# A change to a kernel

A Trainium2 kernel in Tile for eight cores. Each change is traced through the code before it is run; then its result is given, and at the end why.

## The inputs

From the reference program:

~~~python
kernel_name = 'mk_xattn_ffn_d1_seqx_r4_acd5a2'
~~~

The reference program's inputs, by name, type and shape, before any split over the cores:

~~~text
x: bfloat16 [16, 256, 256]
ctx_1024: bfloat16 [16, 256, 256]
L0_xattn_Wq: bfloat16 [256, 256]
L0_xattn_Wk: bfloat16 [256, 256]
L0_xattn_Wv: bfloat16 [256, 256]
L0_xattn_Wo: bfloat16 [256, 256]
L0_ffn_gate_w: bfloat16 [2, 256]
L0_ffn_w1: bfloat16 [2, 256, 1024]
L0_ffn_b1: bfloat16 [2, 1024]
L0_ffn_w2: bfloat16 [2, 1024, 256]
L0_ffn_b2: bfloat16 [2, 256]
L0_ffn_sw1: bfloat16 [256, 1024]
L0_ffn_sb1: bfloat16 [1024]
L0_ffn_sw2: bfloat16 [1024, 256]
L0_ffn_sb2: bfloat16 [256]
~~~

## The kernel

This version passes the check below.

~~~python
from contextlib import ExitStack
from concourse import mybir
from concourse.masks import make_identity
BF = mybir.dt.bfloat16
F32 = mybir.dt.float32
I32 = mybir.dt.int32
ALU = mybir.AluOpType
ACTF = mybir.ActivationFunctionType
AX = mybir.AxisListType
ET = mybir.EngineType
H = 16
SAFE = 80.0**2 / 16.0
def input_shard_spec():
    c = ("core_a", "core_b", "hbm")
    return {"x": (c, None, None), "ctx_1024": (c, None, None)}
def kernel(tc, ins, outs):
    nc = tc.nc
    x, ctx, out = ins["x"], ins["ctx_1024"], outs[0]
    Wq, Wk, Wv, Wo = (ins["L0_xattn_W" + c] for c in "qkvo")
    V = nc.vector
    S = nc.scalar
    P = nc.gpsimd
    T = nc.tensor
    with (
        tc.sbuf_pool(name="const", bufs=1) as cp,
        tc.sbuf_pool(name="work", bufs=2) as wp,
        tc.sbuf_pool(name="pt", bufs=10) as ptp,
        tc.psum_pool(name="ps", bufs=2) as ps,
        tc.psum_pool(name="pv", bufs=2) as pvp,
        ExitStack() as phase,
    ):
        pools = {}
        xs = cp.tile([128, 2, 2, 256], BF, name="xs")
        cs = cp.tile([128, 2, 2, 256], BF, name="cs")
        wn = [cp.tile([128, 2, 256], BF, name=f"wn{i}") for i in range(4)]
        def ld(eng, dst, src):
            eng.dma_start(out=dst, in_=src)
        def wld(eng, i, w):
            ld(eng, wn[i][:], w.rearrange("(k p) d -> p k d", p=128))
        def xld(b):
            ld(nc.sync, xs[:, b], x[b].rearrange("(p s) d -> p s d", s=2))
        def cld(b):
            ld(nc.sync, cs[:, b], ctx[b].rearrange("(k p) d -> p k d", k=2))
        wld(nc.sync, 1, Wq)
        wld(nc.scalar, 0, Wk)
        xld(0)
        cld(0)
        xld(1)
        wld(nc.sync, 2, Wv)
        cld(1)
        wld(nc.sync, 3, Wo)
        rows = cp.tile([28, 128], BF, name="rows")
        b2 = cp.tile([3, 256], BF, name="b2")
        ld(nc.sync, rows[0:16, :], ins["L0_ffn_b1"].rearrange("e (j p) -> (e j) p", p=128))
        ld(nc.sync, rows[16:24, :], ins["L0_ffn_sb1"].rearrange("(j p) -> j p", p=128))
        ld(nc.sync, rows[24:28, :], ins["L0_ffn_gate_w"].rearrange("e (k p) -> (e k) p", p=128))
        ld(nc.sync, b2[0:2, :], ins["L0_ffn_b2"][:, :])
        ld(nc.sync, b2[2:3, :], ins["L0_ffn_sb2"].rearrange("(o d) -> o d", o=1))
        w1 = [cp.tile([128, 2, 1024], BF, name=f"w1_{e}") for e in range(3)]
        w2 = [cp.tile([128, 8, 256], BF, name=f"w2_{e}") for e in range(3)]
        for e in (2, 1, 0):
            src = ins["L0_ffn_sw1"] if e == 2 else ins["L0_ffn_w1"][e]
            ld(nc.sync, w1[e][:], src.rearrange("(k p) h -> p k h", p=128))
        for e in (2, 1, 0):
            src = ins["L0_ffn_sw2"] if e == 2 else ins["L0_ffn_w2"][e]
            ld(nc.sync, w2[e][:], src.rearrange("(j p) d -> p j d", p=128))
        ident = cp.tile([128, 128], BF, name="ident")
        warm = cp.tile([128, 256], BF, name="warm")
        mhalf = cp.tile([128, 2], F32, name="mhalf")
        mult = cp.tile([128, 1], F32, name="mult")
        ones = cp.tile([3, 128], BF, name="ones")
        vbd = [cp.tile([128, 2, H, 34], BF, name=f"vbd{b}") for b in range(2)]
        meo = cp.tile([128, 2], F32, name="meo")
        hind = cp.tile([128, 8], BF, name="hind")
        dia3 = cp.tile([128, 128], BF, name="dia3")
        hindw = cp.tile([128, 2, 8], BF, name="hindw")
        ones128 = cp.tile([128, 1], BF, name="ones128")
        wT = [cp.tile([128, 2, 256], BF, name=f"wT{i}") for i in range(4)]
        x1 = [cp.tile([128, 2, 256], F32, name=f"x1_{b}") for b in range(2)]
        x1b = [cp.tile([128, 2, 256], F32, name=f"x1b_{b}") for b in range(2)]
        ys = [[cp.tile([128, 256], BF, name=f"ys{b}{s}") for s in range(2)] for b in range(2)]
        every = [[cp.tile([128, 8, 256], BF, name=f"every{b}{s}") for s in range(2)] for b in range(2)]
        qT = [[cp.tile([128, 2, 256], BF, name=f"qT{b}{e}") for e in range(2)] for b in range(2)]
        kT = [[cp.tile([128, 2, 256], BF, name=f"kT{b}{e}") for e in range(2)] for b in range(2)]
        cT = [cp.tile([128, 2, 256], BF, name=f"cT{b}") for b in range(2)]
        xT = [cp.tile([128, 2, 256], BF, name=f"xT{b}") for b in range(2)]
        hT = [cp.tile([128, 24, 256], BF, name=f"hT{b}") for b in range(2)]
        ac = [cp.tile([128, 2, 4, 256], BF, name=f"ac{b}") for b in range(2)]
        bias = cp.tile([128, 28], F32, name="bias")
        behind = cp.tile([1, 8], BF, name="behind")
        gd = cp.tile([128, 2], F32, name="gd")
        gw = cp.tile([128, 2, 128], BF, name="gw")
        b2bc = cp.tile([128, 256], F32, name="b2bc")
        def mm(dt=F32):
            return ps.tile([128, 512 if dt == F32 else 1024], dt, tag="mm", name="mm")
        def pvt(dt=F32):
            return pvp.tile([128, 512 if dt == F32 else 1024], dt, tag="pv", name="pv")
        def sct(dt=F32):
            return pools["at"].tile([128, 2, 512 if dt == F32 else 1024], dt, tag="sc", name="sc")
        def acopy(out, in_):
            S.activation(out=out, in_=in_, func=ACTF.Copy)
        def vcopy(out, in_):
            V.tensor_copy(out=out, in_=in_)
        def two(t):
            return t.rearrange("p (k f) -> p k f", k=2)
        def weight_T(i, copy, pt):
            pt = two(pt[:, 0:512])
            for ik in range(2):
                for ok in range(2):
                    T.transpose(pt[:, ik, ok * 128 : ok * 128 + 128], wn[i][:, ok, ik * 128 : ik * 128 + 128], ident[:])
            copy(out=wT[i][:], in_=pt)
        def token_T(src, o, copy, pt):
            pt = two(pt[:, 0:512])
            for s in range(2):
                for k in range(2):
                    T.transpose(pt[:, k, s * 128 : s * 128 + 128], src[:, s, k * 128 : k * 128 + 128], ident[:])
            copy(out=o[:], in_=pt)
        def ln_sums(src):
            st = wp.tile([128, 2, 6], F32, name="st")
            for s in range(2):
                V.bn_stats(out=st[:, s], in_=src[:, s])
            return st
        def ln_rstd(st):
            mv = wp.tile([128, 2, 2], F32, name="mv")
            rs = wp.tile([128, 2], F32, name="rs")
            for s in range(2):
                V.bn_aggr(out=mv[:, s], in_=st[:, s])
            V.tensor_scalar(out=rs[:], in0=mv[:, :, 1], scalar1=1e-5, scalar2=None, op0=ALU.add)
            P.tensor_tensor(out=rs[:], in0=rs[:], in1=mhalf[:], op=ALU.pow)
            return mv, rs
        def ln_stats(src):
            return ln_rstd(ln_sums(src))
        def ln_apply(src, mv, rs):
            xn = wp.tile([128, 2, 256], BF, name="xn")
            for s in range(2):
                V.tensor_scalar(
                    out=xn[:, s], in0=src[:, s], scalar1=mv[:, s, 0:1], scalar2=rs[:, s : s + 1],
                    op0=ALU.subtract, op1=ALU.mult,
                )
            return xn
        def proj_T(p, w, src, ot):
            for k in range(2):
                T.matmul(p, lhsT=wT[w][:, k, ot * 128 : ot * 128 + 128], rhs=src[:, k], start=k == 0, stop=k == 1)
        def k_odd(b, p, ot):
            S.activation(out=kT[b][1][:, ot], in_=p, func=ACTF.Copy, scale=meo[:, 1:2])
        def k_even(b, p, ot):
            S.activation(out=kT[b][0][:, ot], in_=p, func=ACTF.Copy, scale=meo[:, 0:1])
        def key_bounds(b, squares, pn):
            for ot in range(2):
                for s in range(2):
                    for i, sq in enumerate(squares[ot]):
                        T.matmul(
                            pn[:, ot, s], lhsT=sq[:, s * 128 : s * 128 + 128], rhs=hindw[:, ot],
                            start=i == 0, stop=i == len(squares[ot]) - 1,
                        )
            bad = cp.tile([128, 32], BF, name=f"bad{b}")
            V.tensor_scalar(
                out=bad[:], in0=pn.rearrange("p o s h -> p (o s h)"), scalar1=SAFE, scalar2=None, op0=ALU.is_gt
            )
            return bad
        def count_unsafe(b, bad, pf):
            T.matmul(pf[0:1, 0:32], lhsT=ones128[:], rhs=bad[:], start=True, stop=True)
            count = cp.tile([1, 1], I32, name=f"count{b}")
            with nc.allow_low_precision("whole numbers up to 128"):
                V.tensor_reduce(out=count[:], in_=pf[0:1, 0:32], axis=AX.X, op=ALU.max)
            return count
        def load_count(count):
            return nc.values_load(
                count[0:1, 0:1], engines=[ET.PE, ET.DVE], min_val=0, max_val=128,
                skip_runtime_bounds_check_because="a count of 128 tokens",
            )
        def values_mm(b, p):
            for s in range(2):
                for k in range(2):
                    T.matmul(p[:, s], lhsT=cT[b][:, k, s * 128 : s * 128 + 128], rhs=wT[2][:, k], start=k == 0, stop=k == 1)
        def values(b, p, copy):
            vs = wp.tile([128, 2, 256], BF, name="vs")
            copy(vs[:], p)
            return vs
        def place_values(b, vs):
            for c in range(2):
                pr_ = slice(64 * c, 64 * c + 64)
                P.tensor_copy(
                    out=vbd[b][pr_, :, :, 17 * c : 17 * c + 16], in_=vs[pr_].rearrange("p s (h d) -> p s h d", d=16)
                )
        def unit(n):
            return n // 4, n // 2 % 2, n % 2
        def qk(n, qs, ks):
            ot, e, w = unit(n)
            sc = sct()
            for kt in range(2):
                for i in range(2):
                    r = slice(32 * (2 * w + i), 32 * (2 * w + i) + 32)
                    T.matmul(
                        sc[:, i, kt * 256 : kt * 256 + 256],
                        lhsT=ks[e][r, ot, kt * 128 : kt * 128 + 128], rhs=qs[e][r, ot], start=True, stop=True,
                    )
            return sc
        def ex(sc, p, scale):
            S.activation(out=p[:].rearrange("p i k q -> p i (k q)"), in_=sc[:], func=ACTF.Exp, scale=scale)
        def ptile():
            return ptp.tile([128, 2, 2, 256], BF, name="p")
        def pv(b, units, pts, between):
            os, rrs = [], []
            for n in units:
                ot, e, w = unit(n)
                o = pvt()
                os.append(o)
                for i in range(2):
                    for s in range(2):
                        for kt in range(2):
                            f = 34 * (4 * i + 2 * s + kt)
                            T.matmul(
                                o[:, f : f + 34], lhsT=pts[n][:, i, kt, s * 128 : s * 128 + 128],
                                rhs=vbd[b][:, kt, 8 * ot + 4 * w + 2 * i + e], start=True, stop=True,
                            )
            between()
            for o in os:
                rr = wp.tile([128, 16], F32, name="rr")
                rrs.append(rr)
                V.reciprocal(out=rr[:], in_=o[:, 0:272].rearrange("p (n f) -> p n f", f=17)[:, :, 16])
            for n, o, rr in zip(units, os, rrs):
                ot, e, w = unit(n)
                V.tensor_tensor(
                    out=ac[b][:, :, :, 128 * ot + 64 * w : 128 * ot + 64 * w + 64].rearrange(
                        "p s c (i e d) -> p e i (s c) d", i=2, e=2
                    )[:, e],
                    in0=o[:, 0:272].rearrange("p (i m f) -> p i m f", i=2, f=17)[:, :, :, 0:16],
                    in1=rr[:].rearrange("p (i m o) -> p i m o", i=2, o=1).to_broadcast([128, 2, 8, 16]),
                    op=ALU.mult,
                )
        def shift_by_max(b):
            ind = cp.tile([128, 256], BF, name=f"ind{b}")
            mng = cp.tile([128, 2, 128], BF, name=f"mng{b}")
            rowc = cp.tile([128, 4], F32, name=f"rowc{b}")
            idc = ident[:].rearrange("p (g u d) -> p g u d", g=4, u=2)
            iv = ind[:].rearrange("p (c q) -> p c q", c=4)
            for e in range(2):
                V.memset(ind[:], 0.0)
                for c in range(4):
                    V.tensor_reduce(out=rowc[:, c : c + 1], in_=idc[:, :, 1 - e, c], axis=AX.X, op=ALU.add)
                    V.tensor_scalar(out=iv[:, c], in0=iv[:, c], scalar1=rowc[:, c : c + 1], scalar2=None, op0=ALU.add)
                V.tensor_scalar(out=qT[b][e][:], in0=qT[b][e][:], scalar1=meo[:, e : e + 1], scalar2=None, op0=ALU.mult)
                for s in range(2):
                    for ot in range(2):
                        V.memset(mng[:, ot], 0.0)
                        for g in range(4):
                            r = slice(32 * g, 32 * g + 32)
                            pm = mm()
                            T.matmul(
                                pm[:, 0:256], lhsT=qT[b][e][r, ot, s * 128 : s * 128 + 128], rhs=kT[b][e][r, ot],
                                start=True, stop=True,
                            )
                            c0 = 32 * g + 16 * (1 - e)
                            V.tensor_reduce(
                                out=mng[:, ot, c0 : c0 + 4],
                                in_=pm[:, 0:256].rearrange("p (c q) -> p c q", c=4),
                                axis=AX.X, op=ALU.max, negate=True,
                            )
                    for ot in range(2):
                        pmt = mm(BF)
                        T.transpose(pmt[:, 0:128], mng[:, ot], ident[:])
                        qs = qT[b][e][:, ot, s * 128 : s * 128 + 128]
                        V.tensor_tensor(out=qs, in0=qs, in1=pmt[:, 0:128], op=ALU.add)
                for ot in range(2):
                    V.tensor_tensor(out=kT[b][e][:, ot], in0=kT[b][e][:, ot], in1=ind[:], op=ALU.add)
        def out_proj(b, aT, po):
            for s in range(2):
                for k in range(2):
                    T.matmul(po[:, s], lhsT=aT[:, k, s * 128 : s * 128 + 128], rhs=wT[3][:, k], start=k == 0, stop=False)
                T.matmul(po[:, s], lhsT=ident[:], rhs=xs[:, b, s], start=False, stop=True)
        def gate_split(xT):
            pg = mm()
            for k in range(2):
                T.matmul(pg[:, 0:256], lhsT=gw[:, k], rhs=xT[:, k], start=k == 0, stop=k == 1)
            xe = wp.tile([128, 2, 2, 256], BF, name="xe")
            for k in range(2):
                V.scalar_tensor_tensor(out=xe[:, 1, k], in0=pg[:, 0:256], scalar=0.0, in1=xT[:, k], op0=ALU.is_gt, op1=ALU.mult)
            P.tensor_tensor(out=xe[:, 0], in0=xT[:], in1=xe[:, 1], op=ALU.subtract)
            return [xe[:, 0], xe[:, 1], xT]
        JS = list(range(16, 24)) + list(range(8, 16)) + list(range(0, 8))
        def hidden(b, j, xx, ph, on_act):
            e = j // 8
            for k in range(2):
                T.matmul(ph, lhsT=w1[e][:, k, (j % 8) * 128 : (j % 8) * 128 + 128], rhs=xx[:, k], start=k == 0, stop=k == 1)
            if on_act:
                S.activation(out=hT[b][:, j], in_=ph, func=ACTF.Relu, bias=bias[:, j : j + 1])
            else:
                V.tensor_scalar(out=hT[b][:, j], in0=ph, scalar1=bias[:, j : j + 1], scalar2=0.0, op0=ALU.add, op1=ALU.max)
        def ff(part):
            if part == 2:
                return pvt()[:, 0:256]
            return pools["ff"].tile([128, 512], F32, tag=f"ff{part}", name=f"ff{part}", bufs=2)[:, 0:256]
        def hidden_n(b, n, xx, ph=None):
            j = JS[n]
            if ph is None:
                ph = ff((0, 2, 1)[n % 3] if b or n > 15 else (1, 1, 0, 0)[n % 4])
            hidden(b, j, xx[j // 8], ph, n % 2 == 0 if b else n > 0 and (n < 14 or n % 3 != 2))
        def ffn_out(b, s):
            py = ff(1)
            for n, j in enumerate(JS):
                T.matmul(py, lhsT=hT[b][:, j, s * 128 : s * 128 + 128], rhs=w2[j // 8][:, j % 8], start=n == 0, stop=n == 23)
            V.tensor_tensor(out=ys[b][s][:], in0=py, in1=x1b[b][:, s], op=ALU.add)
        def after(b):
            st = {}
            def a0():
                st["aT"] = wp.tile([128, 2, 256], BF, name="aT")
                half(0, vcopy if b == 0 else acopy)
            def half(ot, copy=vcopy):
                pa = mm()[:, 0:256]
                for s in range(2):
                    for c in range(4):
                        T.matmul(
                            pa[:, s * 128 : s * 128 + 128], lhsT=ac[b][:, s, c, ot * 128 : ot * 128 + 128],
                            rhs=(dia3 if c == 3 else ident)[:], start=c == 0, stop=c == 3,
                        )
                copy(out=st["aT"][:, ot], in_=pa)
            def a1():
                half(1)
            def a2():
                st["po"] = two(mm()[:])
                out_proj(b, st["aT"], st["po"])
                st["sums"] = ln_sums(st["po"])
            def a3():
                st["ln"] = ln_rstd(st["sums"])
            def a4():
                st["xn"] = ln_apply(st["po"], *st["ln"])
            def a4b():
                acopy(x1[b][:], st["po"])
            def a4c():
                P.tensor_tensor(
                    out=x1b[b][:], in0=x1[b][:],
                    in1=b2bc[:].rearrange("p (o d) -> p o d", o=1).to_broadcast([128, 2, 256]), op=ALU.add,
                )
            def a5():
                st["x2T"] = wp.tile([128, 2, 256], BF, name="x2T")
                token_T(st["xn"], st["x2T"], vcopy if b == 0 else acopy, mm(BF)[:])
            def a6():
                st["xx"] = gate_split(st["x2T"])
            return st, [a0, a1, a2, a3, a4, a4b, a5, a6, a4c]
        ev = [e[:] for es in every for e in es]
        with (
            tc.collective(replica_groups=[list(range(8))], shared_outs=ev, sems=4) as cc,
            tc.manual_schedule(engines={ET.PE, ET.Activation, ET.DVE, ET.Pool}),
        ):
            pools["at"] = phase.enter_context(tc.psum_pool(name="at", bufs=2))
            V.memset(warm[:], 0.0)
            make_identity(nc, ident[:])
            P.memset(mhalf[:], -0.5)
            wps = sct()
            def pad(n):
                for _ in range(n):
                    T.matmul(wps[:, 0, 0:256], lhsT=warm[:, 0:128], rhs=warm[:], start=True, stop=True)
            pad(11)
            for r in range(4):
                V.memset(mult[32 * r : 32 * r + 32, :], float(r + 1))
            V.memset(ones[:], 1.0)
            V.memset(ones128[:], 1.0)
            V.memset(vbd[0][:], 0.0)
            for b in range(2):
                if b == 1:
                    P.memset(vbd[1][:], 0.0)
                for c in range(2):
                    (V if b == 0 else P).memset(vbd[b][64 * c : 64 * c + 64, :, :, 17 * c + 16 : 17 * c + 17], 1.0)
            P.tensor_scalar(out=dia3[:], in0=ident[:], scalar1=mult[:], scalar2=None, op0=ALU.mult)
            idv = ident[:].rearrange("p (g e d) -> p e g d", g=4, e=2)
            for e in range(2):
                V.tensor_reduce(out=meo[:, e : e + 1], in_=idv[:, e], axis=AX.XY, op=ALU.add)
            with nc.allow_low_precision("sums of zeros and one 1"):
                V.tensor_reduce(out=hind[:], in_=ident[:].rearrange("p (h d) -> p h d", d=16), axis=AX.X, op=ALU.add)
            ln0 = ln_stats(xs[:, 0])
            weight_T(1, acopy, mm(BF)[:])
            weight_T(0, acopy, mm(BF)[:])
            token_T(cs[:, 0], cT[0], vcopy, pvt(BF)[:])
            gr = two(pvt()[:, 0:256])
            for ot in range(2):
                for k in range(2):
                    w = wT[1][:, k, ot * 128 : ot * 128 + 128]
                    T.matmul(gr[:, ot], lhsT=w, rhs=w, start=k == 0, stop=k == 1)
            sums1 = ln_sums(xs[:, 1])
            gab = cp.tile([128, 2, 128], BF, name="gab")
            S.activation(out=gab[:], in_=gr, func=ACTF.Abs)
            pad(1)
            pk = [mm(), mm()]
            k2 = [wp.tile([128, 256], BF, name="k2") for _ in range(2)]
            for ot in range(2):
                proj_T(pk[ot][:, 0:256], 0, cT[0], ot)
                S.activation(out=k2[ot][:], in_=pk[ot][:, 0:256], func=ACTF.Square)
            ph = pvt()[:, 0:16].rearrange("p (o h) -> p o h", o=2)
            for ot in range(2):
                T.matmul(ph[:, ot], lhsT=gab[:, ot], rhs=hind[:], start=True, stop=True)
            xn = ln_apply(xs[:, 0], *ln0)
            k_odd(0, pk[0][:, 0:256], 0)
            k_even(0, pk[0][:, 0:256], 0)
            hb = hind[:].rearrange("p (o h) -> p o h", o=1).to_broadcast([128, 2, 8])
            V.tensor_tensor(out=hindw[:], in0=ph, in1=hb, op=ALU.mult)
            ln1 = ln_rstd(sums1)
            w2p = sct(BF)
            weight_T(2, lambda out, in_: None, w2p[:, 0])
            token_T(cs[:, 1], cT[1], lambda out, in_: None, w2p[:, 1])
            acopy(wT[2][:], two(w2p[:, 0, 0:512]))
            x0p = pvt(BF)[:]
            token_T(xn, xT[0], lambda out, in_: None, x0p)
            bad0 = key_bounds(0, [[k2[0][:]], [k2[1][:]]], pvt()[:, 0:32].rearrange("p (o s h) -> p o s h", o=2, s=2))
            V.tensor_copy(out=xT[0][:], in_=two(x0p[:, 0:512]))
            pad(2)
            count0 = count_unsafe(0, bad0, pvt())
            V.tensor_scalar(out=kT[0][0][:, 1], in0=pk[1][:, 0:256], scalar1=meo[:, 0:1], scalar2=None, op0=ALU.mult)
            pad(1)
            vcopy(cT[1][:], two(w2p[:, 1, 0:512]))
            pq = pvt()[:, 0:256]
            proj_T(pq, 1, xT[0], 0)
            acopy(qT[0][0][:, 0], pq)
            pq = pvt()[:, 0:256]
            proj_T(pq, 1, xT[0], 1)
            acopy(qT[0][0][:, 1], pq)
            k_odd(0, pk[1][:, 0:256], 1)
            for ot in range(2):
                P.tensor_copy(out=qT[0][1][:, ot], in_=qT[0][0][:, ot])
            v0p = two(sct()[:, 0])
            values_mm(0, v0p)
            unsafe = load_count(count0)
            with tc.If(unsafe > 0):
                shift_by_max(0)
            pend = {}
            st = {}
            def start_unit(b, n):
                pend[b, n] = ptile()
                ex(qk(n, qT[b], kT[b]), pend[b, n], 0.25)
            def R(b, *units, between=lambda: None):
                return lambda: pv(b, units, {n: pend[b, n] for n in units}, between)
            place_values(0, values(0, v0p, vcopy))
            xn1 = ln_apply(xs[:, 1], *ln1)
            def f_k1():
                pk = two(mm()[:])
                for ot in range(2):
                    proj_T(pk[:, ot], 0, cT[1], ot)
                st["k1"] = wp.tile([128, 2, 256], BF, name="k1")
                vcopy(st["k1"][:], pk)
            def f_k1e():
                k1 = st["k1"]
                st["sq"] = wp.tile([128, 2, 256], BF, name="k21")
                P.tensor_tensor(out=st["sq"][:], in0=k1[:], in1=k1[:], op=ALU.mult)
                for e in range(2):
                    P.tensor_tensor(
                        out=kT[1][e][:], in0=k1[:],
                        in1=meo[:, e : e + 1].rearrange("p (k o) -> p k o", o=1).to_broadcast([128, 2, 256]), op=ALU.mult,
                    )
            def f_x1():
                token_T(xn1, xT[1], vcopy, mm(BF)[:])
            def f_q1():
                pq = two(mm()[:])
                for ot in range(2):
                    proj_T(pq[:, ot], 1, xT[1], ot)
                st["pq"] = pq
            def f_q1e():
                V.tensor_copy(out=qT[1][0][:], in_=st["pq"])
                P.tensor_copy(out=qT[1][1][:], in_=qT[1][0][:])
            def f_v1():
                p = two(mm()[:])
                values_mm(1, p)
                place_values(1, values(1, p, acopy))
            def f_const():
                m = pvt()
                T.matmul(m[:, 0:28], lhsT=rows[:], rhs=ident[0:28, 0:28], start=True, stop=True)
                V.tensor_copy(out=bias[:], in_=m[:, 0:28])
                V.tensor_tensor(out=gd[:], in0=bias[:, 26:28], in1=bias[:, 24:26], op=ALU.subtract)
                P.tensor_copy(out=gw[:], in_=gd[:].rearrange("p (k o) -> p k o", o=1).to_broadcast([128, 2, 128]))
            def f_b2():
                m = mm()[:, 0:256]
                T.matmul(m, lhsT=ones[:], rhs=b2[:], start=True, stop=True)
                acopy(b2bc[:], m)
            def f_norm():
                pn = mm()[:, 0:32].rearrange("p (o s h) -> p o s h", o=2, s=2)
                st["bad1"] = key_bounds(1, [[st["sq"][:, ot]] for ot in range(2)], pn)
            def f_wo():
                weight_T(3, vcopy, mm(BF)[:])
            def f_flag():
                st["count1"] = count_unsafe(1, st["bad1"], mm())
            def f_if():
                with tc.If(load_count(st["count1"]) > 0):
                    shift_by_max(1)
            s0, steps0 = after(0)
            s1, steps1 = after(1)
            def f_pad(n):
                p = mm()
                for _ in range(n):
                    T.matmul(p[:, 0:256], lhsT=warm[:, 0:128], rhs=warm[:], start=True, stop=True)
            def fill(n):
                return lambda: f_pad(n)
            def U(n):
                return lambda: start_unit(n // 8, n % 8)
            half0, half1, wo0, rstd0, ln0_, x1c0, x2t0, gate0, x1b0 = steps0
            def Hn(*units):
                def run():
                    for n in units:
                        hidden_n(0, n, s0["xx"] if n > 7 else [None, None, s0["x2T"]])
                return run
            def to_ff():
                phase.close()
                pools["ff"] = phase.enter_context(tc.psum_pool(name="ff", bufs=2, reuse_waits="tile"))
                ff(0), ff(1)
            order = (
                U(0), f_k1, U(1), f_x1, f_const, f_k1e, U(2), R(0, 0), f_wo, U(3), f_q1, f_q1e,
                U(4), R(0, 1), fill(2), f_norm, U(5), R(0, 2), f_flag, U(6), R(0, 3), fill(3), U(7), R(0, 4, between=f_if), f_v1,
                R(0, 5), U(8), R(0, 6), fill(2), R(0, 7), U(9), half0, fill(1), half1, U(10),
                wo0, U(11), R(1, 0, between=rstd0), U(12), fill(3), U(13), fill(3), ln0_, U(14), fill(1), x2t0,
                R(1, 1), x1c0, U(15), to_ff, R(1, 2), Hn(0, 1), gate0, Hn(2, 3), R(1, 3),
                Hn(4, 5), R(1, 4), Hn(6, 7), R(1, 5), Hn(8, 9), R(1, 6), steps1[0], Hn(10, 11), R(1, 7), f_b2, x1b0, Hn(12, 13),
            )
            for f in order:
                f()
            def send(b, s):
                cc.remote_dma_broadcast_einops(every[b][s][:], ys[b][s][:], remote_sem=cc.sems[2 * b + s], repeat="R p f -> S p R f")
            n = 14
            for f, k in zip(steps1[1:5], (1, 3, 3, 2)):
                for _ in range(k):
                    hidden_n(0, n, s0["xx"])
                    n += 1
                f()
            for n in range(n, 24):
                hidden_n(0, n, s0["xx"])
            ffn_out(0, 0)
            send(0, 0)
            steps1[5]()
            steps1[8]()
            steps1[6]()
            ffn_out(0, 1)
            send(0, 1)
            steps1[7]()
            for n in range(24):
                hidden_n(1, n, s1["xx"])
            for s in range(2):
                ffn_out(1, s)
                send(1, s)
            for b in range(2):
                for s in range(2):
                    cc.wait_inc(cc.sems[2 * b + s], 16, acquire=[every[b][s][:]])
        ov = out.rearrange("(r b) (p s) d -> b s p r d", b=2, s=2)
        for b in range(2):
            for s in range(2):
                eng = nc.scalar if (b, s) == (1, 0) else nc.sync
                if (b, s) == (1, 0):
                    eng.dma_start(out=behind[:], in_=ys[1][1][0:1, 0:8])
                eng.dma_start(out=ov[b, s], in_=every[b][s][:])
~~~

## The check

Each version is built for the chip and then run in the instruction-level simulator with its race detector on. The run must end, and the outputs must be finite and agree with the reference within bounds. A version can fail by a data race, a semaphore race, a deadlock, NaN or inf, wrong values, a read of memory that it has not written, or a refusal by the build. The simulator fills memory that was never written with NaN and refuses most reads of bytes that still belong to an earlier tile. Tile gives a tile its slot at its first write; tiles of one tag take their slots in the order in which the code first writes them, while other ready work may be reordered; a deadlock over slots is found when the kernel is built.

## Change 1, to the kernel above

~~~diff
--- before.py
+++ after.py
@@ -118,7 +118,7 @@
         def ln_sums(src):
             st = wp.tile([128, 2, 6], F32, name="st")
             for s in range(2):
-                V.bn_stats(out=st[:, s], in_=src[:, s])
+                V.bn_stats(out=st[:, s], in_=src[s])
             return st
         def ln_rstd(st):
             mv = wp.tile([128, 2, 2], F32, name="mv")
@@ -134,7 +134,7 @@
             xn = wp.tile([128, 2, 256], BF, name="xn")
             for s in range(2):
                 V.tensor_scalar(
-                    out=xn[:, s], in0=src[:, s], scalar1=mv[:, s, 0:1], scalar2=rs[:, s : s + 1],
+                    out=xn[:, s], in0=src[s], scalar1=mv[:, s, 0:1], scalar2=rs[:, s : s + 1],
                     op0=ALU.subtract, op1=ALU.mult,
                 )
             return xn
@@ -267,8 +267,8 @@
         def out_proj(b, aT, po):
             for s in range(2):
                 for k in range(2):
-                    T.matmul(po[:, s], lhsT=aT[:, k, s * 128 : s * 128 + 128], rhs=wT[3][:, k], start=k == 0, stop=False)
-                T.matmul(po[:, s], lhsT=ident[:], rhs=xs[:, b, s], start=False, stop=True)
+                    T.matmul(po[s], lhsT=aT[:, k, s * 128 : s * 128 + 128], rhs=wT[3][:, k], start=k == 0, stop=False)
+                T.matmul(po[s], lhsT=ident[:], rhs=xs[:, b, s], start=False, stop=True)
         def gate_split(xT):
             pg = mm()
             for k in range(2):
@@ -318,7 +318,12 @@
             def a1():
                 half(1)
             def a2():
-                st["po"] = two(mm()[:])
+                if b == 0:
+                    st["po"] = [mm()[:, 0:256], mm()[:, 0:256]]
+                else:
+                    p = two(mm()[:])
+                    st["po"] = [p[:, 0], p[:, 1]]
+                    st["both"] = p
                 out_proj(b, st["aT"], st["po"])
                 st["sums"] = ln_sums(st["po"])
             def a3():
@@ -326,7 +331,11 @@
             def a4():
                 st["xn"] = ln_apply(st["po"], *st["ln"])
             def a4b():
-                acopy(x1[b][:], st["po"])
+                if b == 0:
+                    for s in range(2):
+                        acopy(x1[b][:, s], st["po"][s])
+                else:
+                    acopy(x1[b][:], st["both"])
             def a4c():
                 P.tensor_tensor(
                     out=x1b[b][:], in0=x1[b][:],
@@ -334,7 +343,7 @@
                 )
             def a5():
                 st["x2T"] = wp.tile([128, 2, 256], BF, name="x2T")
-                token_T(st["xn"], st["x2T"], vcopy if b == 0 else acopy, mm(BF)[:])
+                token_T(st["xn"], st["x2T"], vcopy if b == 0 else acopy, (pvt if b == 0 else mm)(BF)[:])
             def a6():
                 st["xx"] = gate_split(st["x2T"])
             return st, [a0, a1, a2, a3, a4, a4b, a5, a6, a4c]
@@ -368,7 +377,7 @@
                 V.tensor_reduce(out=meo[:, e : e + 1], in_=idv[:, e], axis=AX.XY, op=ALU.add)
             with nc.allow_low_precision("sums of zeros and one 1"):
                 V.tensor_reduce(out=hind[:], in_=ident[:].rearrange("p (h d) -> p h d", d=16), axis=AX.X, op=ALU.add)
-            ln0 = ln_stats(xs[:, 0])
+            ln0 = ln_stats([xs[:, 0, 0], xs[:, 0, 1]])
             weight_T(1, acopy, mm(BF)[:])
             weight_T(0, acopy, mm(BF)[:])
             token_T(cs[:, 0], cT[0], vcopy, pvt(BF)[:])
@@ -377,7 +386,7 @@
                 for k in range(2):
                     w = wT[1][:, k, ot * 128 : ot * 128 + 128]
                     T.matmul(gr[:, ot], lhsT=w, rhs=w, start=k == 0, stop=k == 1)
-            sums1 = ln_sums(xs[:, 1])
+            sums1 = ln_sums([xs[:, 1, 0], xs[:, 1, 1]])
             gab = cp.tile([128, 2, 128], BF, name="gab")
             S.activation(out=gab[:], in_=gr, func=ACTF.Abs)
             pad(1)
@@ -389,7 +398,7 @@
             ph = pvt()[:, 0:16].rearrange("p (o h) -> p o h", o=2)
             for ot in range(2):
                 T.matmul(ph[:, ot], lhsT=gab[:, ot], rhs=hind[:], start=True, stop=True)
-            xn = ln_apply(xs[:, 0], *ln0)
+            xn = ln_apply([xs[:, 0, 0], xs[:, 0, 1]], *ln0)
             k_odd(0, pk[0][:, 0:256], 0)
             k_even(0, pk[0][:, 0:256], 0)
             hb = hind[:].rearrange("p (o h) -> p o h", o=1).to_broadcast([128, 2, 8])
@@ -430,7 +439,7 @@
             def R(b, *units, between=lambda: None):
                 return lambda: pv(b, units, {n: pend[b, n] for n in units}, between)
             place_values(0, values(0, v0p, vcopy))
-            xn1 = ln_apply(xs[:, 1], *ln1)
+            xn1 = ln_apply([xs[:, 1, 0], xs[:, 1, 1]], *ln1)
             def f_k1():
                 pk = two(mm()[:])
                 for ot in range(2):
@@ -502,9 +511,9 @@
                 ff(0), ff(1)
             order = (
                 U(0), f_k1, U(1), f_x1, f_const, f_k1e, U(2), R(0, 0), f_wo, U(3), f_q1, f_q1e,
-                U(4), R(0, 1), fill(2), f_norm, U(5), R(0, 2), f_flag, U(6), R(0, 3), fill(3), U(7), R(0, 4, between=f_if), f_v1,
-                R(0, 5), U(8), R(0, 6), fill(2), R(0, 7), U(9), half0, fill(1), half1, U(10),
-                wo0, U(11), R(1, 0, between=rstd0), U(12), fill(3), U(13), fill(3), ln0_, U(14), fill(1), x2t0,
+                U(4), R(0, 1), fill(2), f_norm, U(5), R(0, 2), f_flag, U(6), R(0, 3), fill(3), U(7), R(0, 4, between=f_if), R(0, 5),
+                R(0, 6), U(8), R(0, 7), half0, f_v1, fill(1), half1, U(9),
+                wo0, U(10), U(11), R(1, 0, between=rstd0), U(12), fill(3), U(13), fill(3), ln0_, U(14), fill(1), x2t0,
                 R(1, 1), x1c0, U(15), to_ff, R(1, 2), Hn(0, 1), gate0, Hn(2, 3), R(1, 3),
                 Hn(4, 5), R(1, 4), Hn(6, 7), R(1, 5), Hn(8, 9), R(1, 6), steps1[0], Hn(10, 11), R(1, 7), f_b2, x1b0, Hn(12, 13),
             )
~~~

### Trace

1. The diff, in order.
- `ln_sums`: reads `src[s]` instead of `src[:, s]`.
- `ln_apply`: the same change on `in0`.
- `out_proj`: writes `po[s]` instead of `po[:, s]`.
- `a2`: for b == 0, takes two tiles of tag `mm` (pool `ps`, `bufs=2`). For b == 1, takes one tile plus `st["both"]`.
- `a4b`: for b == 0, two ACT copies into `x1[0][:, s]`. For b == 1, one copy from `both`.
- `a5`: for b == 0, the transposes go to a `pv` tile instead of an `mm` tile.
- Call sites of `ln_stats`, `ln_sums` and `ln_apply` on `xs`: now pass lists of two [128, 256] views.
- `order`: R(0,6) moves before U(8); `f_v1` moves after `half0`; U(9) and U(10) move later; `fill(2)` and one `fill(1)` go away.

2. Operands of the list form. `xs` is [128, 2, 2, 256], so `xs[:, 0, 0]` is [128, 256], exactly what `xs[:, 0][:, 0]` was. `ln0`, `sums1`, `xn` and `xn1` are the four users on `xs`, and all four are converted. The other users are `a2` and `a4`, which pass `st["po"]`, a list in both branches. No caller is left with a bare tile, which would have indexed partitions. The shapes agree.

3. `out_proj`, b == 0. `po[0]` is `mm()[:, 0:256]`, 1024 bytes at the start of one bank, and `po[1]` is the same in a second bank. Each group opens with `start=k == 0` and ends on the identity matmul with `stop=True`. Before, both halves shared one bank, with the s=0 group finished before the s=1 group opened. With two banks no clear of written-bits can reach the other half. For b == 1 the views `p[:, 0]` and `p[:, 1]` equal the old `po[:, s]`. Values are sound on both paths.

4. `a4b`, b == 0: `acopy(x1[b][:, s], st["po"][s])` fills both halves of `x1[0]` before `x1b0` (a4c) reads them. For b == 1, `st["both"]` is set in `a2` before `a4b` looks it up. No missing name.

5. `a5`, b == 0: `(pvt if b == 0 else mm)(BF)[:]` is 1024 bf16, one 2 KiB bank, and `token_T` uses the first 512 columns. At `x2t0`, R(1,0) has already been issued in full, and its `pv` tile is last read by its `tensor_tensor`, earlier on DVE. R(1,1) takes its `pv` tile afterwards. Two `pv` slots are enough here.

6. Slots of `p` (pool `pt`, `bufs=10`). U(0) to U(7) take eight, and before U(8) R(0,0) to R(0,6) have been issued. U(8) to U(15) need eight more, with batch 0 entirely read by R(0,7), before U(9). The count stays under ten.

7. `f_v1` moved: does `vbd[1]` get its values before R(1,0)? `f_v1` comes right after `half0`, before `wo0` and R(1,0); `place_values(1, ...)` is issued on Pool there and Tile orders the read behind it. `cT[1]` and `wT[2]` were written long before. Its `mm` tile is read by the `acopy` inside `values`, so it comes free without later work. This move is harmless.

8. `mm` slots around `wo0`. `half0`, `f_v1`, `fill(1)` and `half1` each use one tile whose readers are issued at once (or none, for the fill). Then `wo0` runs `[mm()[:, 0:256], mm()[:, 0:256]]`, and `out_proj` first writes both. Question: when are these two slots released? The readers of both are `bn_stats` in `a2`, `tensor_scalar` in `ln0_` (a4), and the two `acopy` calls in `x1c0` (a4b). The last of these is `x1c0`, so from `wo0` to `x1c0` no `mm` slot is free.

9. Does anything between them ask for tag `mm`? The new order reads `wo0, U(10), U(11), R(1, 0, between=rstd0), U(12), fill(3), U(13), fill(3), ln0_, U(14), fill(1), x2t0, R(1, 1), x1c0`. U uses `sct()`, R uses `pvt()`, `x2t0` now uses `pvt`. But `fill(n)` calls `f_pad`, whose body is `p = mm()` followed by matmuls into `p[:, 0:256]`. That is a third `mm` tile against two slots, at three places.

10. Before the change this span held only one `mm` tile, so the fills and `x2t0` took turns in the other slot. That slot is now `po[1]`.

11. Can the first `fill(3)` be satisfied some other way? Its first matmul on PE needs the release of `po[0]` or `po[1]`, hence the `x1c0` copy on ACT. The region is under `tc.manual_schedule(engines={ET.PE, ET.Activation, ET.DVE, ET.Pool})`, which by its name and engine set keeps the written order on those engines; its body is not printed. On ACT, the Exp of U(13) and of U(14) stand before the `x1c0` copies. Exp of U(13) needs the `qk` matmuls of U(13), which stand after `fill(3)` on PE. So PE waits on ACT for the copy, and ACT waits on PE for the scores: a cycle.

12. A second arm closes too: `po[s]` must also be read by `ln0_` on DVE, but the release needs all accessors, so `x1c0` alone already keeps it. A reordering that hoists the `x1c0` copies and `ln0_` ahead of the fills, or one that lets the `qk` matmuls of U(13) and U(14) pass the fills on PE, could break the cycle, and the manual order on PE, ACT and DVE stands against it.

13. b == 1 takes one `mm` tile in `a2`. Between `steps1[2]` and `steps1[5]` only `hidden_n` runs, with `ff`/`pvt` tiles. `steps1[6]` takes its `mm` after the copy. No fault there.

14. Weighing: values, shapes, banks and the moved `f_v1` all hold. The one fault is the slot demand of three live `mm` tiles with `bufs=2`, and it is independent of data and timing. It is met while the kernel is built, since a deadlock over slots is found then. The forecast is a deadlock at the first `fill(3)` after `wo0`.

Verdict before the run: it deadlocks (chance of passing: 4 in 100).

### Result

The version deadlocked.

~~~text
concourse.bass_interp.DeadlockException: Deadlock detected!
Tile mm_972 (needed by I-973, InstMatmult from kernel.py::497) is waiting for a slot of tag 'mm' (without tag= or offset=, a tile's tag is its name) of pool 'ps' (bufs=2); all of that tag's slots are held by mm_922, mm_923.
If the tiles on a line above must be live at the same time, raise bufs= for their tag or give some of them another tag.
Core 0, ins I-974, InstMatmult from kernel.py::497 deadlocked waiting for instruction I-973, InstMatmult from kernel.py::497 to start in instruction I-974
Core 0, ins I-975, InstMatmult from kernel.py::497 deadlocked waiting for instruction I-974, InstMatmult from kernel.py::497 to start in instruction I-975
Core 0, ins I-978, InstMatmult from kernel.py::194 deadlocked waiting for instruction I-975, InstMatmult from kernel.py::497 to start in instruction I-978
Core 0, ins I-979, InstMatmult from kernel.py::194 deadlocked waiting for instruction I-978, InstMatmult from kernel.py::194 to start in instruction I-979
Core 0, ins I-980, InstMatmult from kernel.py::194 deadlocked waiting for instruction I-978, InstMatmult from kernel.py::194 to start in instruction I-980
Core 0, ins I-982, InstActivation from kernel.py::200 deadlocked waiting for instruction I-978, InstMatmult from kernels/tile_ow
~~~

## Trying a fix

Steps 8, 9 and 11 found this fault: mm_922 and mm_923 are the two `st["po"]` tiles of `wo0`, and mm_972, first written by I-973, is the `p = mm()` of the first `fill(3)`. Here the fills can take a tag whose readers all stand earlier, which `pv` has.

~~~diff
--- before.py
+++ after.py
@@ -493,5 +493,5 @@
             s1, steps1 = after(1)
             def f_pad(n):
-                p = mm()
+                p = pvt()
                 for _ in range(n):
                     T.matmul(p[:, 0:256], lhsT=warm[:, 0:128], rhs=warm[:], start=True, stop=True)
~~~

No `mm` tile is now asked for between `wo0` and `x1c0`; `gate0` asks after both copies. Each fill waits for at most an earlier `pv` tile, whose readers on DVE stand before it and need no later PE work. Both tags keep one bank per tile and the same `bufs=2`, so PSUM stays at eight banks. The main risk is a hidden fault in the moved `f_v1` and units; their `p` and `mm` counts fit. Chance of passing: 90 in 100.

The patched version passed the check.

The run confirms that the slot fault is gone and that the moved units and `f_v1` pass; the patched version was not run on a chip. The patch cures the fault and keeps all of change 1. Its one line moves all six fills, though only the two `fill(3)` after `wo0` needed it: the three before `wo0` gain waits for `pv` tiles and give up their independence of those readers. No other place needs mending.

## Why change 1 failed

The deciding rule, which the message itself states, is that a tile of a tag waits until one of its `bufs` slots is free. Before the change the output projection of batch 0 took a single tile, so the other slot of the tag was left to the fills and to `x2t0`. The change moved `x2t0` to `pv` but left the fills behind. The wait cannot end: a slot comes free only after an `x1c0` copy, which stands on ACT behind the Exp of U(13), and that Exp needs matmuls that stand on PE behind the fill.

On a chip. The build stops while the instructions are being ordered, so no program exists and nothing reaches a chip.

The trace in hindsight. The forecast was right, by the real cause. Steps 8, 9 and 11 decided it, and the patched version bears them out.

Step 1 is false in "`fill(2)` and one `fill(1)` go away": only the second `fill(2)` goes; the order has two `fill(1)` before and two after.

Step 13 is false in "only `hidden_n` runs": `steps1[3]`, `steps1[4]`, `ffn_out(0, 0)` and `send(0, 0)` also stand between `steps1[2]` and `steps1[5]`. None of them takes an `mm` tile, so its conclusion holds.

Step 12 is false in "A second arm closes too": on DVE nothing that `ln0_` needs or queues behind waits for a fill that comes after `wo0`, so `ln0_` can run and need not be hoisted; only the `x1c0` copies on ACT close the cycle.

Steps 11 and 12 rested on the unprinted body of `manual_schedule`; the chain of waits in the message settles that the fill was not bypassed. No second fault was named, and the passing run showed none.

To carry over. When a change splits one PSUM tile into two of the same tag, list every request for that tag, padding helpers included, between the first write and the last reader, and count the live tiles against `bufs`. A request beyond `bufs` only waits, unless every use that would free a slot itself waits for that request, directly or through a chain of waits, the order of an engine included; then it deadlocks.
